# A change to a kernel

A Trainium2 kernel in Tile. Each change is traced through the code before it is run; then its result is given, and at the end why.

## The inputs

From the reference program:

~~~python
kernel_name = 'mk_gps_d1_gnn_r8_0d0820'
~~~

The reference program's inputs, by name, type and shape:

~~~text
x: float32 [1250, 512]
src: int32 [40000]
dst: int32 [40000]
L0_gnn_W1: float32 [512, 1024]
L0_gnn_b1: float32 [1024]
L0_gnn_W2: float32 [1024, 512]
L0_gnn_b2: float32 [512]
L0_gnn_eps: float32 [1]
L0_mix_W_qkv: float32 [1536, 512]
L0_mix_W_out: float32 [512, 512]
L0_mix_b_out: float32 [512]
L0_ffn_router_w: float32 [16, 512]
L0_ffn_router_b: float32 [16]
L0_ffn_w1: float32 [16, 256, 512]
L0_ffn_b1: float32 [16, 256]
L0_ffn_w2: float32 [16, 512, 256]
L0_ffn_b2: float32 [16, 512]
~~~

## The kernel

This version passes the check below. Parts that the changes do not touch are left out, as marked.

~~~python
from contextlib import ExitStack
import concourse.bass as bass
import concourse.tile as tile
from concourse import mybir
from concourse._compat import with_exitstack
F32 = mybir.dt.float32
F32R = mybir.dt.float32r
F16 = mybir.dt.float16
I32 = mybir.dt.int32
U32 = mybir.dt.uint32
AF = mybir.ActivationFunctionType
ALU = mybir.AluOpType
AX = mybir.AxisListType
PSUM = bass.MemoryType.PSUM
DRAM = bass.MemoryType.DRAM
N = 1250
D = 512
HID = 1024
H, DH = 8, 64
E, FF = 16, 256
NE = 40000
LN_EPS = 1e-5
P = 128
NT = (N + P - 1) // P
ROWS = [min(P, N - t * P) for t in range(NT)]
DC = D // P
HC = HID // P
FC = FF // P
HP = H // 2
GROUPS = [(0, 4), (4, 3), (7, 3)]
CHUNKS = [(t * P, sum(ROWS[t:t + n])) for t, n in GROUPS]
WMAX = max(w for _, w in CHUNKS)
PROJ = [(0, 2), (2, 2), (4, 3), (7, 3)]
GIN = [(7, 3), (0, 3), (3, 4)]
ROUTES = [(7, 3), (0, 3), (3, 2), (5, 2)]
GW = 4 * P
XR = 5
BT = 2
EARLY = 4
SQ = (8, 3)
SQUARES = 64
SCALE_AT = 20
WO = 12
VIA = (12, 13)
NCK = (NE + P - 1) // P
TAIL = NE - (NCK - 1) * P
BANK = 51
def window(c):
    part = (c + 0.5) / NCK
    half = 3 + 19 * (part * (1 - part)) ** 0.5
    lo = max(round(c * P * N / NE - half), 0)
    end = min(int((c * P + P - 1) * N / NE + half) + 1, N)
    split_at = GIN[0][0] * P
    for k in list(range(0, split_at, BANK)) + list(range(split_at, N, BANK)):
        if lo + 1 == k:
            lo = k
        elif k == end - 1:
            end = k
    return lo, end - lo
LO, WIDE = zip(*[window(c) for c in range(NCK)])
WIN = max(WIDE)
AG = 4
SLOTS = 27
MAXSLOTS = E + (2 * N - E) // P
PLACES = E * NT
DUMMY = N
XS = 2048.0
@with_exitstack
def gps_layer(ctx: ExitStack, tc: tile.TileContext, x, edges, spans, eye, g_w1, g_b1, g_w2, g_b2, g_eps,
              w_qkv, w_out, b_out, router_w, router_b, e_w1, e_b1, e_w2, e_b2, out):
    nc = tc.nc
    def f32(ap):
        return ap.bitcast(F32)
    def everywhere(ap, n):
        return bass.AP(tensor=ap.tensor, offset=ap.offset, ap=[[0, n], [1, ap.shape[-1]]])
    const = ctx.enter_context(tc.tile_pool(name="const", bufs=1))
    small = ctx.enter_context(tc.tile_pool(name="small", bufs=4))
    dram = ctx.enter_context(tc.tile_pool(name="dram", bufs=1, space=DRAM))
    d_base = dram.tile([2, P, DC, N], F32, name="d_base")
    d_xr = dram.tile([NT * P, D], F32, name="d_xr")
    d_q = dram.tile([2, D, N], F32, name="d_q")
    d_k = dram.tile([2, D, N], F32, name="d_k")
    d_w = dram.tile([2, E, P, 2, DC * FF], F16, name="d_w")
    d_y = dram.tile([N + P, D + E], F32, name="d_y")
    ident = const.tile([P, P], F32, name="ident")
    ln_eps = const.tile([P, 1], F32, name="ln_eps")
    nc.vector.memset(ln_eps, LN_EPS)
    b1 = const.tile([P, HC], F32, name="b1")
    eps1 = const.tile([P, 1], F32, name="eps1")
    flag = const.tile([1, 1], I32, name="flag")
    k_exp = const.tile([P, 1], I32, name="k_exp")
    v_exp = const.tile([P, 1], I32, name="v_exp")
    o_exp = const.tile([P, 1], I32, name="o_exp")
    esquares = const.tile([P, 4, E], F32, name="esquares")
    e_exp = esquares[:, :3].bitcast(I32)
    def layernorm(dst, src, r):
        stats = small.tile([P, nc.vector.BN_STATS_DIM], F32, name="stats")
        nc.vector.bn_stats(stats[:r], src[:r])
        mv = small.tile([P, nc.vector.BN_AGGR_DIM], F32, name="mv")
        nc.vector.bn_aggr(mv[:r], stats[:r])
        rstd = small.tile([P, 1], F32, name="rstd")
        nc.scalar.activation(rstd[:r], mv[:r, 1:2], AF.Sqrt, bias=ln_eps[:r])
        nc.vector.reciprocal(rstd[:r], rstd[:r])
        nc.vector.tensor_scalar(dst[:r], src[:r], mv[:r, 0:1], rstd[:r], op0=ALU.subtract, op1=ALU.mult)
    def transposed(pt, src, r, pe=nc.tensor):
        for c in range(DC):
            pe.transpose(pt[:, c, :r], src[:r, c * P:(c + 1) * P], ident[:r, :r])
    def split(hi, lo, src, sub):
        nc.scalar.copy(hi, src)
        sub.tensor_tensor(lo, src, f32(hi), ALU.subtract)
    def three(ps, terms, pe=nc.tensor, begin=True, end=True):
        n = len(terms)
        for i, ((ah, al), (bh, bl)) in enumerate(terms):
            pe.matmul(ps, ah, bh, start=(begin and i == 0), stop=False)
            pe.matmul(ps, al, bh, start=False, stop=False)
            pe.matmul(ps, ah, bl, start=False, stop=(end and i == n - 1))
    ps1 = ExitStack()
    mmp = ps1.enter_context(tc.tile_pool(name="mmp", bufs=4, space=PSUM))
    avp = ps1.enter_context(tc.tile_pool(name="avp", bufs=2, space=PSUM))
    cntp = ps1.enter_context(tc.tile_pool(name="cntp", bufs=2, space=PSUM))
    def counting():
        split_at = GIN[0][0] * P
        for start, stop in ((split_at, N), (0, split_at)):
            own = [c for c in range(NCK) if LO[c] < stop and LO[c] + WIDE[c] > start]
            parts = []
            for c in own:
                d, end = max(LO[c], start), min(LO[c] + WIDE[c], stop)
                parts.append([])
                while d < end:
                    k = start + (d - start) // BANK * BANK
                    n = min(end, k + BANK) - d
                    parts[-1].append((k, d, n))
                    d += n
            final = {k: c for c, ps in zip(own, parts) for k, d, n in ps}
            banks = {}
            for i, c in enumerate(own):
                if i % AG == 0:
                    n = min(AG, len(own) - i)
                    a4 = ep.tile([P, P, AG], F16, name="a4", bufs=3)
                    nc.vector.tensor_tensor(a4[:, :, :n], io_lo[:, :, :n],
                                            low[:, None, c:c + n].to_broadcast([P, P, n]), ALU.is_equal)
                b = ep.tile([P, NT, WIN], F16, name="b", bufs=7)
                turn = next(onehots)
                turn.tensor_scalar(b[:, :, :WIDE[c]], io_win[:, :, :WIDE[c]], win[:, c:c + 1], None,
                                        op0=ALU.is_equal)
                for k, d, n in parts[i]:
                    new = k not in banks
                    if new:
                        banks[k] = cntp.tile([P, NT, BANK], F32, name="cnt")
                    nc.tensor.matmul(banks[k][:, :, d - k:d - k + n], a4[:, :, i % AG],
                                     b[:, :, d - LO[c]:d - LO[c] + n], start=new, stop=(c == final[k]),
                                     skip_group_check=True)
                    if c == final[k]:
                        w = min(BANK, stop - k)
                        nc.scalar.copy(cts[start][:, :, k - start:k - start + w], banks.pop(k)[:, :, :w])
                yield
    def share(of, on):
        k = 0
        while True:
            k += of
            yield nc.gpsimd if k >= on else nc.vector
            k %= on
    counter = counting()
    onehots = share(0, 1)
    def count(n):
        for _ in range(n):
            next(counter, None)
    keep = ExitStack()
    ctp = keep.enter_context(tc.tile_pool(name="ctp", bufs=1))
    cts = {0: ctp.tile([P, NT, GIN[0][0] * P], F16, name="ct0")}
    x16 = ctp.tile([P, 2, NT, D], F16, name="x16")
    first = ExitStack()
    xop = ExitStack()
    ep = xop.enter_context(tc.tile_pool(name="edges", bufs=1, side="right"))
    cts[GIN[0][0] * P] = ep.tile([P, NT, N - GIN[0][0] * P], F16, name="ct1")
    low = ep.tile([P, NCK], F16, name="low")
    win = ep.tile([P, NCK], F32, name="win")
    io_lo = ep.tile([P, P, AG], F16, name="io_lo")
    io_win = ep.tile([P, NT, WIN], F16, name="io_win")
    wk = first.enter_context(tc.tile_pool(name="wk", bufs=6))
    xo = xop.enter_context(tc.tile_pool(name="xo", bufs=1, side="right"))
    hpool = xop.enter_context(tc.tile_pool(name="heads", bufs=2, side="right"))
    xT = xo.tile([P, 2, DC, N], F32R, name="xT", tag="xo")
    wq = hpool.tile([P, 2, DC, D], F32R, name="wq", tag="head")
    wk_ = hpool.tile([P, 2, DC, D], F32R, name="wk_", tag="head")
    lna = ExitStack()
    lw = lna.enter_context(tc.tile_pool(name="lnw", bufs=2))
    xts = {}
    xns = {}
    stats = {}
    flat = {}
    wts = []
    ALLBUT = {mybir.EngineType.PE, mybir.EngineType.Activation, mybir.EngineType.DVE, mybir.EngineType.Pool,
              mybir.EngineType.SP}
    def load_x(t):
        r = ROWS[t]
        xts[t] = lw.tile([P, D], F32, name="xt", bufs=NT)
        nc.sync.dma_start(xts[t][:r], x[t * P:t * P + r, :])
    def load_w(c0, c):
        st = lw.tile([P, D], F32, name="wst", bufs=4) if c0 < 2 * D else lw.tile([P, D], F32, name="xt", bufs=NT)
        nc.sync.dma_start(st, w_qkv[c * P:(c + 1) * P, c0:c0 + D])
        wts.append(st)
    def weights(w, c, sub, first=False):
        nc.scalar.copy(w[:, 0, c, :], wts[0])
        lo = sub.tensor_tensor(w[:, 1, c, :], wts[0], f32(w[:, 0, c, :]), ALU.subtract)
        if first:
            tc.keep_in_program_order(lo)
        wts.pop(0)
    def square(w, which):
        for c in range(DC):
            junk = lw.tile([P, D], F16, name="junk", bufs=1)
            nc.scalar.activation(junk, f32(w[:, 0, c, :]), AF.Square, accum_out=squares[:, which, c:c + 1])
    def pin(t, ins):
        if t < 2:
            tc.keep_in_program_order(ins)
    def norm_a(t):
        r = ROWS[t]
        sums = small.tile([P, nc.vector.BN_STATS_DIM], F32, name="stats")
        pin(t, nc.vector.bn_stats(sums[:r], xts[t][:r]))
        mv = small.tile([P, nc.vector.BN_AGGR_DIM], F32, name="mv")
        pin(t, nc.vector.bn_aggr(mv[:r], sums[:r]))
        rstd = small.tile([P, 1], F32, name="rstd")
        nc.scalar.activation(rstd[:r], mv[:r, 1:2], AF.Sqrt, bias=ln_eps[:r])
        stats[t] = (mv, rstd)
    def norm_b(t):
        r = ROWS[t]
        mv, rstd = stats.pop(t)
        xns[t] = lw.tile([P, D], F32, name="xn", bufs=7)
        pin(t, nc.vector.reciprocal(rstd[:r], rstd[:r]))
        pin(t, nc.vector.tensor_scalar(xns[t][:r], xts[t][:r], mv[:r, 0:1], rstd[:r], op0=ALU.subtract, op1=ALU.mult))
    def norm_c(t):
        r = ROWS[t]
        flat[t] = mmp.tile([P, DC, P], F32, name="mm")
        transposed(flat[t], xns[t], r)
        nc.scalar.copy(xT[:, 0, :, t * P:t * P + r], flat[t][:, :, :r])
    def norm_d(t):
        r = ROWS[t]
        cols = slice(t * P, t * P + r)
        pt = flat[t]
        pin(t, nc.vector.tensor_tensor(xT[:, 1, :, cols], pt[:, :, :r], f32(xT[:, 0, :, cols]), ALU.subtract))
    def norm_f(t):
        r = ROWS[t]
        cols = slice(t * P, t * P + r)
        pt = flat.pop(t)
        bt = lw.tile([P, DC, P], F32, name="bt")
        nc.scalar.activation(bt[:, :, :r], pt[:, :, :r], AF.Copy, scale=eps1)
        nc.sync.dma_start(d_base[0, :, :, cols], bt[:, :, :r])
    def norm_e(t):
        r = ROWS[t]
        xr = lw.tile([P, D], F32, name="xr")
        nc.gpsimd.tensor_add(xr[:r], xts[t][:r], xns[t][:r])
        nc.gpsimd.tensor_add(xr[:r], xr[:r], bias[:r])
        nc.sync.dma_start(d_xr[t * P:t * P + r, :], xr[:r])
        tc.keep_in_program_order(nc.scalar.activation(x16[:r, 0, t, :], xns[t][:r], AF.Copy, scale=XS))
        nc.vector.scalar_tensor_tensor(x16[:r, 1, t, :], xns.pop(t)[:r], XS, x16[:r, 0, t, :], op0=ALU.mult,
                                       op1=ALU.subtract)
    def load_chunk(n, pool, queue=nc.sync, **kw):
        w, e, i = n // (2 * E), n // 2 % E, n % 2
        st = pool.tile([P, D], F32, name="wst", **kw)
        queue.dma_start(st, (e_w1, e_w2)[w][e].rearrange("p a b -> p (a b)")[:, i * D:(i + 1) * D])
        return e, w, i, st
    def expert_squares(ns, pool, ahead, **kw):
        loaded = [load_chunk(n, pool, **kw) for n in ns[:ahead]]
        for n in list(ns[ahead:]) + [None] * len(loaded):
            if n is not None:
                loaded.append(load_chunk(n, pool, **kw))
            e, w, i, st = loaded.pop(0)
            nc.scalar.activation(st, st, AF.Square, accum_out=esquares[:, 2 * w + i, e:e + 1])
            yield
    with tc.tile_pool(name="prep", bufs=1) as pp:
        ei = pp.tile([P, 2, NCK], I32, name="ei")
        lw_ = pp.tile([P, 2, NCK], F16, name="lw_")
        off = pp.tile([P, NCK], F32, name="off")
        t1 = pp.tile([P, NCK], I32, name="t1")
        t2 = pp.tile([P, NCK], F32, name="t2")
        bias = lw.tile([P, D], F32, name="bias", bufs=1)
        squares = pp.tile([P, 3, DC], F32, name="squares")
        ones32 = pp.tile([P, P], F32, name="ones32")
        bias2 = lw.tile([P, D], F32, name="bias2", tag="xr")
        order = ExitStack()
        if True:
# ... lines 282 to 296 left out
            far = pp.tile([P, 1], F32, name="far")
# ... lines 298 to 300 left out
            nc.vector.tensor_tensor(off, win, lw_[:, 1], ALU.is_ge)
            nc.vector.scalar_tensor_tensor(off, win, 0.0, off, op0=ALU.is_lt, op1=ALU.max)
            nc.vector.tensor_reduce(far, off, AX.X, ALU.max)
            pf = avp.tile([1, P], F32, name="pf", tag="pav")
            nc.tensor.transpose(pf, far, ident)
            pin(0, nc.vector.tensor_reduce(flag, pf, AX.X, ALU.max))
            norm_b(0)
            norm_b(1)
            norm_c(0)
            norm_c(1)
            for c in range(DC):
                weights(wq, c, nc.vector if c % 2 else nc.gpsimd, c % 2)
            norm_d(0)
            norm_d(1)
        many = nc.values_load(flag[0:1, 0:1], min_val=0, max_val=1)
        with tc.If(many > 0):
            nc.sync.dma_start(ei[:, 0, :], edges[:, 0, :])
            stray_edges(tc, x, ei, off, everywhere(g_eps, P), ident, layernorm, transposed, d_base, dram, mmp)
        def edge_values():
            nc.vector.tensor_scalar(t1, ei[:, 0, :], P - 1, None, op0=ALU.bitwise_and)
            nc.vector.tensor_copy(low, t1)
            nc.vector.memset(low[TAIL:, NCK - 1:], -1.0)
            nc.vector.tensor_scalar(t1, ei[:, 0, :], 7, None, op0=ALU.arith_shift_right)
            nc.vector.tensor_copy(t2, t1)
            nc.vector.scalar_tensor_tensor(win, t2, float(WIN), win, op0=ALU.mult, op1=ALU.add)
            nc.vector.scalar_tensor_tensor(win, off, -1e4, win, op0=ALU.mult, op1=ALU.add)
        def exponents(i, n):
            ps = avp.tile([P, n * DC], F32, name="pf", tag="pav")
            nc.tensor.matmul(ps, ones32, squares[:, i:i + n, :].rearrange("p a b -> p (a b)"), start=True, stop=True)
            total = small.tile([P, n], F32, name="total")
            nc.vector.tensor_reduce(total, ps.rearrange("p (a b) -> p a b", a=n), AX.X, ALU.add)
            e = small.tile([P, n], I32, name="exps")
            nc.vector.tensor_scalar(e, total.bitcast(I32), 23, None, op0=ALU.arith_shift_right)
            return e
        def power(dst, e, top, most):
            nc.vector.tensor_scalar(e, e, 1, None, op0=ALU.add)
            nc.vector.tensor_scalar(e, e, 1, None, op0=ALU.arith_shift_right)
            nc.vector.tensor_scalar(e, e, -1, top, op0=ALU.mult, op1=ALU.add)
            nc.vector.tensor_scalar(e, e, most, None, op0=ALU.min)
            nc.vector.tensor_scalar(dst, e, 23, None, op0=ALU.arith_shift_left)
        def key_scale():
            e = exponents(0, 2)
            both = small.tile([P, 1], I32, name="both")
            nc.vector.tensor_tensor(both, e[:, 0:1], e[:, 1:2], ALU.add)
            power(k_exp, both, 273, 250)
            nc.vector.tensor_scalar(o_exp, both, -1, 381, op0=ALU.mult, op1=ALU.add)
        def value_scale():
            e = exponents(2, 1)
            power(v_exp, e, 200, 200)
            nc.vector.tensor_tensor(o_exp, o_exp, e, ALU.subtract)
            nc.vector.tensor_scalar(o_exp, o_exp, 1, 254, op0=ALU.max, op1=ALU.min)
            nc.vector.tensor_scalar(o_exp, o_exp, 23, None, op0=ALU.arith_shift_left)
        def project(w, pr, ci):
            a, n = PROJ[ci][0] * P, sum(ROWS[PROJ[ci][0]:sum(PROJ[ci])])
            ps = mmp.tile([P, WMAX], F32, name="mm")
            m = slice(pr * P, (pr + 1) * P)
            three(ps[:, :n], [((w[:, 0, c, m], w[:, 1, c, m]), (xT[:, 0, c, a:a + n], xT[:, 1, c, a:a + n]))
                              for c in range(DC)])
            return ps
        def projected(ps, dst, scale, pr, ci):
            a, n = PROJ[ci][0] * P, sum(ROWS[PROJ[ci][0]:sum(PROJ[ci])])
            hi = wk.tile([P, WMAX], F32R, name="qhi", tag="wk")
            lo = wk.tile([P, WMAX], F32R, name="qlo", tag="wk")
            nc.scalar.activation(hi[:, :n], ps[:, :n], AF.Copy, scale=scale)
            nc.vector.scalar_tensor_tensor(lo[:, :n], ps[:, :n], scale, f32(hi[:, :n]), op0=ALU.mult, op1=ALU.subtract)
            for i, t in ((0, hi), (1, lo)):
                nc.sync.dma_start(dst[i, pr * P:(pr + 1) * P, a:a + n], f32(t[:, :n]))
        stages = {
            0: "a2 a3", 1: "b2 b3", 2: "c2", 3: "d2 c3", 4: "d3", 5: "a4", 6: "b4 a5", 7: "c4 b5", 8: "d4 c5 a6",
            9: "d5 b6 e0", 10: "c6 e1", 11: "d6 e2", 12: "a7 e3", 13: "b7 a8", 14: "c7 b8 a9", 15: "d7 c8 b9",
            16: "d8 c9 e4", 17: "d9 e5", 18: "e6", 19: "e7", 20: "e8", 21: "e9"}
        stage = dict(a=norm_a, b=norm_b, c=norm_c, d=norm_d, e=norm_e)
        counts = {u: 4 for u in range(18, 32)}
        if True:
            nc.gpsimd.memset(ones32, 1.0)
            nc.gpsimd.iota(io_lo, pattern=[[1, P], [0, AG]], base=0, channel_multiplier=0,
                           allow_small_or_imprecise_dtypes=True)
            nc.gpsimd.iota(io_win.rearrange("p a b -> p (a b)"), pattern=[[1, NT * WIN]], base=0, channel_multiplier=0,
                           allow_small_or_imprecise_dtypes=True)
            nc.gpsimd.memset(x16[:, :, NT - 1, :], 0.0)
            nc.vector.tensor_scalar_add(eps1, eps1, 1.0)
            norm_f(0)
            norm_f(1)
            late = []
            u = 0
            squared = 0.0
            wv = None
            for ci in range(len(PROJ)):
                for w, dst, scale in ((wq, d_q, DH ** -0.5), (wk_, d_k, f32(k_exp))):
                    for pr in range(HP):
                        if u == 28:
                            wv = hpool.tile([P, 2, DC, D], F32R, name="wv", tag="head")
                        late.append((project(w, pr, ci), dst, scale, pr, ci))
                        if len(late) > 1:
                            projected(*late.pop(0))
                        if u < DC:
                            load_x(u + 6)
                            weights(wk_, u, nc.gpsimd)
                        if u == 0:
                            square(wq, 0)
                        if u == 3:
                            square(wk_, 1)
                            key_scale()
                        if u == 4:
                            nc.sync.dma_start(ei[:, 0, :], edges[:, 0, :])
                            nc.sync.dma_start(bias, everywhere(g_b2, P))
                            nc.sync.dma_start(bias2, everywhere(b_out, P))
                            nc.sync.dma_start(b1, g_b1)
                            nc.gpsimd.tensor_add(bias, bias, bias2)
                        for name in stages.get(u, "").split():
                            stage[name[0]](int(name[1:]))
                            if name[0] == "d":
                                norm_f(int(name[1:]))
                        if u == 17:
                            edge_values()
                        if 16 <= u < 20:
                            load_w(2 * D, u - 16)
                        if u >= 28:
                            weights(wv, u - 28, nc.gpsimd)
                        count(counts.get(u, 0))
                        u += 1
                        if u == 6:
                            squaring = expert_squares(range(SQUARES), lw, 3, bufs=4, queue=nc.sync)
                        if u >= 6:
                            squared += 2.4
                            while squared >= 1:
                                next(squaring, None)
                                squared -= 1
            projected(*late.pop(0))
            for _ in squaring:
                pass
            square(wv, 2)
            value_scale()
        order.close()
    lna.close()
    att = ExitStack()
    vp = att.enter_context(tc.tile_pool(name="vp", bufs=1, reuse_waits="tile"))
    v = vp.tile([P, NT, H, 2 * DH], F32R, name="v")
    v16 = vp.tile([P, NT, H, DH], F16, name="v16")
    rp = att.enter_context(tc.tile_pool(name="rp", bufs=6, reuse_waits="tile"))
    for t in range(NT):
        r = ROWS[t]
        cols = slice(t * P, t * P + r)
        ps = mmp.tile([P, D], F32, name="mm")
        three(ps[:r], [((xT[:, 0, c, cols], xT[:, 1, c, cols]), (wv[:, 0, c, :], wv[:, 1, c, :]))
                       for c in range(DC)])
        pv = ps.rearrange("p (h d) -> p h d", h=H)
        nc.scalar.activation(v[:r, t, :, :DH], pv[:r], AF.Copy, scale=f32(v_exp[:r]))
        nc.vector.scalar_tensor_tensor(v[:r, t, :, DH:], pv[:r], f32(v_exp[:r]), f32(v[:r, t, :, :DH]), op0=ALU.mult,
                                       op1=ALU.subtract)
        nc.gpsimd.tensor_copy(v16[:r, t], f32(v[:r, t, :, :DH]))
        count(9)
    oT = xo.tile([P, 2, HP, N], F32R, name="oT", tag="xo")
    def load_head(h):
        t = hpool.tile([P, 3, N], F32R, name="qk", tag="head")
        rows = slice(h * DH, (h + 1) * DH)
        for i in range(2):
            nc.sync.dma_start(f32(t[i * DH:(i + 1) * DH, 0, :]), d_q[i, rows, :])
            for s in range(2):
                nc.sync.dma_start(f32(t[s * DH:(s + 1) * DH, 1 + i, :]), d_k[i, rows, :])
        return t
    def expert_scales():
        ones32 = wk.tile([P, P], F32, name="ones32", tag="wk")
        nc.gpsimd.memset(ones32, 1.0)
        work = wk.tile([P, 8 + FC, E], F32, name="work", tag="wk")
        bias = work[:, 8:].rearrange("p a b -> p (a b)")
        nc.sync.dma_start(bias, e_b1.rearrange("p a b -> p (a b)"))
        nc.vector.tensor_tensor(bias, bias, bias, ALU.mult)
        nc.vector.tensor_reduce(work[:, 4], bias.rearrange("p (a b) -> p a b", b=FC), AX.X, ALU.add)
        nc.vector.tensor_copy(work[:, :4], esquares)
        ps = mmp.tile([P, 5, E], F32, name="psq", tag="mm")
        nc.tensor.matmul(ps.rearrange("p a b -> p (a b)"), ones32, work[:, :5].rearrange("p a b -> p (a b)"),
                         start=True, stop=True)
        half = work[:, :5]
        total = work[:, 5:8]
        nc.vector.tensor_copy(half, ps)
        for w in range(2):
            nc.vector.tensor_tensor(total[:, w], half[:, 2 * w], half[:, 2 * w + 1], ALU.add)
        nc.vector.scalar_tensor_tensor(half[:, 4], total[:, 0], float(D), half[:, 4], op0=ALU.mult, op1=ALU.add)
        nc.vector.tensor_scalar(total[:, 2], half[:, 4], 2.0, None, op0=ALU.mult)
        e = total.bitcast(I32)
        nc.vector.tensor_scalar(e, e, 23, None, op0=ALU.arith_shift_right)
        nc.vector.tensor_scalar(e, e, 1, None, op0=ALU.add)
        nc.vector.tensor_scalar(e, e, 1, None, op0=ALU.arith_shift_right)
        nc.vector.tensor_scalar(e, e, -1, 205, op0=ALU.mult, op1=ALU.add)
        nc.vector.tensor_scalar(e, e, 187, None, op0=ALU.min)
        nc.vector.tensor_scalar(e_exp, e, 23, None, op0=ALU.arith_shift_left)
    onehots = share(0, 1)
    squaring = expert_squares(range(SQUARES, 4 * E), wk, 2, tag="wk")
    units = [(h, ci, m) for h in range(H) for ci in range(len(CHUNKS)) for m in range(NT)]
    heads = {0: load_head(0), 1: load_head(1)}
    rs = {}
    pav = {}
    op = {}
    def scores(u):
        h, ci, m = u
        a, w = CHUNKS[ci]
        r = ROWS[m]
        if h not in heads:
            heads[h] = load_head(h)
        qk = heads[h]
        ps = mmp.tile([P, WMAX], F32, name="mm")
        for i in range(2):
            nc.tensor.matmul(ps[:r, :w], qk[:, 1 + i, m * P:m * P + r], qk[:, 0, a:a + w], start=(i == 0), stop=(i == 1))
        hi = rp.tile([P, WMAX], F32R, name="rhi")
        lo = rp.tile([P, WMAX], F16, name="rlo")
        nc.scalar.activation(hi[:r, :w], ps[:r, :w], AF.Relu)
        nc.vector.scalar_tensor_tensor(lo[:r, :w], ps[:r, :w], 0.0, f32(hi[:r, :w]), op0=ALU.max, op1=ALU.subtract)
        rs[u] = (hi, lo)
    def attend(u):
        h, ci, m = u
        a, w = CHUNKS[ci]
        r = ROWS[m]
        if m == 0:
            pav[u[:2]] = avp.tile([P, WMAX], F32, name="pav")
        ps = pav[u[:2]]
        nc.tensor.matmul(ps[:, :w], v[:r, m, h, :], rs[u][0][:r, :w], start=(m == 0), stop=False, skip_group_check=True)
        if m % 2:
            for i in range(2):
                lo = rs.pop((h, ci, m - 1 + i))[1]
                k = ROWS[m - 1 + i]
                nc.tensor.matmul(ps[i * DH:(i + 1) * DH, :w], v16[:k, m - 1 + i, h, :], lo[:k, :w], start=False,
                                 stop=(m == NT - 1), skip_group_check=True)
        if m == NT - 1:
            del pav[u[:2]]
            pr, s = h // 2, h % 2
            if (pr, ci) not in op:
                op[pr, ci] = wk.tile([P, WMAX], F32, name="op", tag="wk")
            o = op[pr, ci]
            tmp = wk.tile([DH, WMAX], F32, name="tmp", tag="wk")
            nc.scalar.activation(tmp[:, :w], ps[DH:, :w], AF.Copy, scale=f32(o_exp[DH:]))
            nc.vector.scalar_tensor_tensor(o[s * DH:(s + 1) * DH, :w], ps[:DH, :w], f32(o_exp[:DH]), tmp[:, :w],
                                           op0=ALU.mult, op1=ALU.add)
            if s == 1:
                split(oT[:, 0, pr, a:a + w], oT[:, 1, pr, a:a + w], o[:, :w], nc.gpsimd)
    LOOK = 3
    for i in range(len(units) + LOOK):
        if i < len(units):
            scores(units[i])
        if i >= LOOK:
            attend(units[i - LOOK])
        count((i + 1) * 120 // len(units) - i * 120 // len(units))
        if i % SQ[1] == 0 and i >= SQ[0]:
            next(squaring, None)
        if i == SCALE_AT:
            expert_scales()
    onehots = share(0, 1)
    wo = hpool.tile([P, 2, HP, D], F32R, name="wo", tag="head")
    for c in range(HP):
        st = wk.tile([P, D], F32, name="wst", tag="wk")
        nc.sync.dma_start(st, w_out[c * P:(c + 1) * P, :])
        split(wo[:, 0, c, :], wo[:, 1, c, :], st, nc.vector)
    att.close()
    first.close()
    g1 = ExitStack()
    g2 = ExitStack()
    gp = g1.enter_context(tc.tile_pool(name="gp", bufs=1, reuse_waits="tile"))
    g0 = ExitStack()
    gw = g0.enter_context(tc.tile_pool(name="gw", bufs=4, reuse_waits="tile"))
    sw = g0.enter_context(tc.tile_pool(name="sw0", bufs=4, reuse_waits="tile"))
    w1 = gp.tile([P, 2, DC, HID], F32R, name="w1")
    def split_experts(ns, pool, ahead, ve=nc.vector, se=nc.scalar, st_=nc.sync, lag=False):
        loaded = [load_chunk(n, pool, bufs=5) for n in ns[:ahead]]
        for n in list(ns[ahead:]) + [None] * ahead:
            if n is not None:
                loaded.append(load_chunk(n, pool, bufs=5))
            e, w, i, st = loaded.pop(0)
            parts = pool.tile([P, 2, D], F16, name="parts", bufs=4)
            scale = f32(e_exp[:, w, e:e + 1])
            se.activation(parts[:, 0], st, AF.Copy, scale=scale)
            if lag:
                yield
            ve.scalar_tensor_tensor(parts[:, 1], st, scale, parts[:, 0], op0=ALU.mult, op1=ALU.subtract)
            st_.dma_start(d_w[w, e, :, :, i * D:(i + 1) * D], parts)
            if not lag:
                yield
    def direct(w, es, to, pool, ve, se, bufs):
        ns = [2 * (w * E + e) + i for e in es for i in range(2)]
        loaded = []
        for n in ns + [None] * (bufs - 1):
            if n is not None:
                loaded.append(load_chunk(n, pool, bufs=bufs))
            if n is not None and len(loaded) < bufs:
                continue
            e, _, i, st = loaded.pop(0)
            scale = f32(e_exp[:, w, e:e + 1])
            hi, lo = (to[:, e, a, i * D:(i + 1) * D] for a in range(2))
            se.activation(hi, st, AF.Copy, scale=scale)
            ve.scalar_tensor_tensor(lo, st, scale, hi, op0=ALU.mult, op1=ALU.subtract)
            yield
    def split_some(n):
        for _ in range(n):
            next(splitting, None)
    def gin_weights(gw, w, src):
        st = gw.tile([P, D], F32, name="wst", bufs=5)
        nc.sync.dma_start(st, src)
        split(w[:, 0], w[:, 1], st, nc.vector)
    def span(ci):
        t, n = GIN[ci]
        return t * P, sum(ROWS[t:t + n])
    rT = {}
    hT = {}
    def counts_of(ci):
        a, w = span(ci)
        start = a if ci == 0 else 0
        return cts[start][:, :, a - start:a - start + w]
    def neigh(ci, c, pool, pe=nc.tensor):
        a, w = span(ci)
        ps = pool()
        for s in range(NT):
            for i in range(2):
                pe.matmul(ps[:, :w], x16[:, i, s, c * P:(c + 1) * P], counts_of(ci)[:, s, :],
                          start=(s == 0 and i == 0), stop=(s == NT - 1 and i == 1))
        return ps
    def load_own(ci, c):
        a, w = span(ci)
        bt = gw.tile([P, GW], F32, name="bt", bufs=BT)
        nc.sync.dma_start(bt[:, :w], d_base[bass.ds(stray, 1), :, c, a:a + w].rearrange("a p n -> (a p) n"))
        return bt
    stray = nc.values_load(flag[0:1, 0:1], engines=(mybir.EngineType.SP,), min_val=0, max_val=1,
                           skip_runtime_bounds_check_because="a comparison's outcome")
    rT[0] = gp.tile([P, 2, DC, GW], F32R, name="rT")
    for c in range(DC):
        bt = load_own(0, c)
        w = span(0)[1]
        ps = neigh(0, c, lambda: mmp.tile([P, GW], F32, name="mm"))
        r = gw.tile([P, GW], F32, name="r", tag="gw")
        nc.vector.scalar_tensor_tensor(r[:, :w], ps[:, :w], 1.0 / XS, bt[:, :w], op0=ALU.mult, op1=ALU.add)
        split(rT[0][:, 0, c, :w], rT[0][:, 1, c, :w], r[:, :w], nc.vector)
    chunks = [2 * (w * E + e) + i for w in range(2) for e in range(VIA[w]) for i in range(2)]
    splitting = split_experts(chunks[:WO], sw, 4)
    for t in range(NT):
        r = ROWS[t]
        cols = slice(t * P, t * P + r)
        xr = gw.tile([P, D], F32, name="xr", tag="gw")
        nc.sync.dma_start(xr[:r], d_xr[t * P:t * P + r, :])
        ps = mmp.tile([P, D], F32, name="mm")
        three(ps[:r], [((oT[:, 0, c, cols], oT[:, 1, c, cols]), (wo[:, 0, c, :], wo[:, 1, c, :]))
                       for c in range(HP)])
        nc.vector.tensor_tensor(xr[:r], ps[:r], xr[:r], ALU.add)
        nc.gpsimd.dma_start(d_xr[t * P:t * P + r, :], xr[:r])
        count(6)
        split_some((t + 1) * WO // NT - t * WO // NT)
        if t < 2 * DC:
            c, k = t // 2, slice((t % 2) * D, (t % 2 + 1) * D)
            gin_weights(sw, w1[:, :, c, k], g_w1[c * P:(c + 1) * P, k])
    count(NCK)
    ps1.close()
    g0.close()
    xop.close()
    rt = ctx.enter_context(tc.tile_pool(name="rt", bufs=1, side="right", reuse_waits="tile"))
    gw = g2.enter_context(tc.tile_pool(name="gw2", bufs=4, side="right", reuse_waits="tile"))
    g3 = ExitStack()
    g4 = ExitStack()
    sw = g3.enter_context(tc.tile_pool(name="sw", bufs=4, side="right", reuse_waits="tile"))
    hp2 = g3.enter_context(tc.tile_pool(name="hp2", bufs=1, side="right", reuse_waits="tile"))
    nps = g4.enter_context(tc.tile_pool(name="nps", bufs=2, space=PSUM, reuse_waits="tile"))
    tps = g4.enter_context(tc.tile_pool(name="tps", bufs=1, space=PSUM, reuse_waits="tile"))
    lps = g4.enter_context(tc.tile_pool(name="lps", bufs=2, space=PSUM, reuse_waits="tile"))
    tab = g4.enter_context(tc.tile_pool(name="tab", bufs=1, space=PSUM, reuse_waits="tile"))
    hps = g4.enter_context(tc.tile_pool(name="hps", bufs=2, space=PSUM, reuse_waits="tile"))
    w2 = hp2.tile([P, 2, HC, D], F32R, name="w2")
    def iota(shape, pattern, name, base=0, mult=0):
        t = rt.tile(shape, F32, name=name)
        nc.gpsimd.iota(t, pattern=pattern, base=base, channel_multiplier=mult, allow_small_or_imprecise_dtypes=True)
        return t
    rw = rt.tile([P, DC, E], F32, name="rw")
    nc.gpsimd.dma_start(rw, router_w.rearrange("(c p) e -> p c e", p=P))
    valid = rt.tile([P, 1], F32, name="valid")
    colid16 = rt.tile([P, PLACES], F16, name="colid16")
    before = rt.tile([P, P], F16, name="before")
    until = rt.tile([E, E], F16, name="until")
    ones = rt.tile([P, P], F16, name="ones")
    upto = rt.tile([P, E], F16, name="upto0")
    u_exp = rt.tile([P, 2, E], I32, name="u_exp")
    e = rt.tile([P, 3, E], I32, name="e")
    rsum = rt.tile([P, E], F32, name="rsum")
    norms = rt.tile([P, NT, 2], F32, name="norms")
    nc.gpsimd.memset(norms, 0.0)
    rb = rt.tile([P, E], F32, name="rb")
    nc.gpsimd.dma_start(rb, everywhere(router_b, P))
    eb1 = rt.tile([P, E, FC], F32, name="eb1")
    nc.gpsimd.dma_start(eb1, e_b1)
    zero = gw.tile([P, D], F32, name="zero", tag="gw")
# ... lines 685 to 693 left out
    spare = rt.tile([1, P], F16, name="spare")
    nc.gpsimd.iota(spare, pattern=[[1, P]], base=DUMMY, channel_multiplier=0, allow_small_or_imprecise_dtypes=True)
    eb2 = rt.tile([4 * E, D], F32R, name="eb2")
    st = gw.tile([4 * E, D], F32, name="eb2_", tag="gw")
    nc.gpsimd.dma_start(st, bass.AP(tensor=e_b2.tensor, offset=e_b2.offset, ap=[[0, 4], [D, E], [1, D]]))
    ptab = tab.tile([P, PLACES], F32, name="ptab")
    class InOrder:
        def __init__(self, engine):
            self.engine = engine
        def __getattr__(self, name):
            def call(*args, **kwargs):
                return tc.keep_in_program_order(getattr(self.engine, name)(*args, **kwargs))
            return call
    ve, se, te, sy = InOrder(nc.vector), InOrder(nc.scalar), InOrder(nc.tensor), nc.sync
    def set_up():
# ... lines 709 to 723 left out
        ones32 = gw.tile([P, P], F32, name="ones32_", tag="gw")
        nc.gpsimd.memset(ones32, 1.0)
        psum = lps.tile([P, E], F32, name="psum", tag="pl")
# ... lines 727 to 744 left out
    def walk(gens):
        for gen in list(gens):
            if next(gen, True):
                gens.remove(gen)
    def group(fill, then=None):
        nonlocal some
        walk(steps_of)
        some += fill
        while some >= 1:
            next(splitting, None)
            some -= 1
        walk(steps_of)
        if biases and next(biases[0], True):
            biases.pop(0)
        if then:
            steps_of.append(then)
    def convolved(ci, c, ps, bt):
        w = span(ci)[1]
        r = gw.tile([P, GW], F32, name="r", tag="gw")
        ve.scalar_tensor_tensor(r[:, :w], ps[:, :w], 1.0 / XS, bt[:, :w], op0=ALU.mult, op1=ALU.add)
        se.copy(rT[ci][:, 0, c, :w], r[:, :w])
        yield False
        ve.tensor_tensor(rT[ci][:, 1, c, :w], r[:, :w], f32(rT[ci][:, 0, c, :w]), ALU.subtract)
        yield True
    def hid(ci, f, ps):
        w = span(ci)[1]
        h = gw.tile([P, GW], F32, name="h", tag="gw")
        se.activation(h[:, :w], ps[:, :w], AF.Relu, bias=b1[:, f:f + 1])
        se.copy(hT[ci][:, 0, f, :w], h[:, :w])
        yield False
        ve.tensor_tensor(hT[ci][:, 1, f, :w], h[:, :w], f32(hT[ci][:, 0, f, :w]), ALU.subtract)
        yield True
    def load_w2(f):
        st = sw.tile([P, D], F32, name="wst", bufs=5)
        sy.dma_start(st, g_w2[f * P:(f + 1) * P, :])
        return st
    def split_w2(f, st):
        se.copy(w2[:, 0, f, :], st)
        yield False
        ve.tensor_tensor(w2[:, 1, f, :], st, f32(w2[:, 0, f, :]), ALU.subtract)
        yield True
    def hidden(ci, fill):
        w = span(ci)[1]
        hT[ci] = hp2.tile([P, 2, HC, GW], F32R, name="hT")
        r = rT.pop(ci)
        for f in range(HC):
            ps = hps.tile([P, GW], F32, name="ph")
# ... lines 792 to 802 left out
    def neighbours(ci, fill):
        rT[ci] = gp.tile([P, 2, DC, GW], F32R, name="rT")
        loaded = [load_own(ci, 0)]
        for c in range(DC):
            if c + 1 < DC:
                loaded.append(load_own(ci, c + 1))
            ps = neigh(ci, c, lambda: nps.tile([P, GW], F32, name="pn"), te)
            spare_bank[0] = hps
            if loaded_w2:
                steps_of.append(split_w2(*loaded_w2.pop(0)))
            group(fill, convolved(ci, c, ps, loaded.pop(0)))
    spare_bank = [None]
    loaded_w2 = []
    def load_xr(t):
        r = ROWS[t]
        xrs[t] = gw.tile([P, D], F32, name="xr2", bufs=XR)
        if r < P:
            nc.gpsimd.memset(xrs[t], 0.0)
        sy.dma_start(xrs[t][:r], d_xr[t * P:t * P + r, :])
    bulk = []
    def tokens(ci, t, fill):
# ... lines 824 to 826 left out
        ps = nps.tile([P, D], F32, name="pn")
# ... lines 828 to 836 left out
    def normed(t, ps):
# ... lines 838 to 843 left out
        stats = small.tile([P, nc.vector.BN_STATS_DIM], F32, name="stats")
        ve.bn_stats(stats[:r], xr[:r])
        mv = small.tile([P, nc.vector.BN_AGGR_DIM], F32, name="mv")
# ... lines 847 to 856 left out
        pt = tps.tile([P, DC, P], F32, name="pt")
        transposed(pt, xr, P, te)
        yield False
        yT = gw.tile([P, DC, P], F32, name="yT", tag="gw")
# ... lines 861 to 867 left out
        if t == t0:
            lgs[ri] = (lps.tile([P, 3, E], F32, name="pl"), rt.tile([P, 3, E], F32, name="lg", bufs=2),
                       rt.tile([P, 3, 8], F32, name="top", bufs=2), rt.tile([P, 3, 8], U32, name="at", bufs=2))
# ... lines 871 to 877 left out
        y = gw.tile([P, D], F32, name="y", tag="gw")
# ... lines 879 to 887 left out
    def route(ri):
# ... lines 889 to 892 left out
        who = rt.tile([P, 3, 2], F32, name="who", bufs=2)
        ve.tensor_copy(who[:, :n], at[:, :n, :2])
        pick = rt.tile([P, 3, 2, E], F32, name="pick", bufs=2)
# ... lines 896 to 901 left out
        both = rt.tile([P, 3, E], F16, name="both", bufs=2)
        ve.tensor_tensor(both[:, :n], pick[:, :n, 0, :], pick[:, :n, 1, :], ALU.add)
        low = rt.tile([P, 3], F32, name="low_", bufs=2)
        ve.tensor_scalar(low[:, :n], top[:, :n, 0], -1.0, None, op0=ALU.mult)
        yield False
        total = rt.tile([P, 3], F32, name="total", bufs=2)
# ... lines 908 to 910 left out
        pr = lps.tile([P, 3, E], F32, name="pl")
        for t in range(n):
            te.matmul(pr[:, t, :], before, both[:, t, :], start=True, stop=False)
            te.matmul(pr[:, t, :], ones, upto, start=False, stop=True)
            more = rt.tile([P, E], F16, name="upto", bufs=3)
# ... lines 916 to 919 left out
        mine = rt.tile([P, 3, 2, E], F32, name="mine", bufs=2)
        ve.tensor_tensor(mine[:, :n], pick[:, :n], pr[:, :n, None, :].to_broadcast([P, n, 2, E]), ALU.mult)
        rank = rt.tile([P, 6], F32, name="rank", bufs=2)
        ve.tensor_reduce(rank[:, :k], mine[:, :n].rearrange("p t k e -> p (t k) e"), AX.X, ALU.add)
        ge = rt.tile([P, 6, NT - 1], F32, name="ge", bufs=2)
        ve.tensor_tensor(ge[:, :k], rank[:, :k, None].to_broadcast([P, k, NT - 1]),
                         steps[:, None, :].to_broadcast([P, k, NT - 1]), ALU.is_ge)
        block = rt.tile([P, 6], F32, name="block", bufs=2)
        ve.tensor_reduce(block[:, :k], ge[:, :k], AX.X, ALU.add)
        col = rt.tile([P, 6], F32, name="col", bufs=2)
# ... lines 930 to 932 left out
        diff = rt.tile([P, 3, 2], F32, name="diff", bufs=2)
# ... lines 934 to 937 left out
        def gates():
            ve.reciprocal(total[:, :n], total[:, :n])
            full = rt.tile([P, 3, 2, E], F32, name="full", bufs=3)
# ... lines 941 to 955 left out
        place = rt.tile([P, 6, P], F16, name="place")
        made = []
        for j in range(k):
            ve.tensor_scalar(place[:, j, :], colid16[:, :P], rank[:, j:j + 1], None, op0=ALU.is_equal)
            told = rt.tile([P, PLACES], F16, name="told", bufs=4)
# ... lines 961 to 973 left out
    def bias2(t, twice):
        nonlocal turning
        r = ROWS[t]
        parts = rt.tile([P, 4, E], F32R, name="parts", bufs=3)
# ... lines 978 to 983 left out
        pg = (mps or tps).tile([4 * E, P], F32, name="pg", tag="mht" if mps else "pt")
        te.transpose(pg, f32(parts).rearrange("p a e -> p (a e)"), ident)
        yield False
        gT = rt.tile([4 * E, P], F32R, name="gT", bufs=2)
# ... lines 988 to 990 left out
        pb = pool.tile([P, D], F32, name="pb", tag=("my", "mh")[t % 2] if mps else "pn" if pool is nps else "ph")
# ... lines 992 to 997 left out
    for ci in range(len(GIN)):
# ... lines 999 to 1005 left out
        for t in range(GIN[ci][0], sum(GIN[ci])):
            if ci == 2 and t == 3:
                g1.close()
                keep.close()
                mp = ctx.enter_context(tc.tile_pool(name="mp", bufs=1, reuse_waits="tile"))
                ew1 = mp.tile([P, E, 2, DC * FF], F16, name="ew1")
# ... lines 1012 to 1023 left out
    mp2 = ctx.enter_context(tc.tile_pool(name="mp2", bufs=1, reuse_waits="tile"))
    ews = (ew1, mp2.tile([P, E, 2, DC * FF], F16, name="ew2"))
# ... lines 1026 to 1031 left out
    pc = lps.tile([E, 1], F32, name="pc", tag="pl")
    nc.tensor.matmul(pc, upto, ones[:, :1], start=True, stop=True)
    more = rt.tile([E, NT - 1], F32, name="more")
    nc.vector.tensor_scalar(more, steps[:E], pc, None, op0=ALU.is_lt)
    blocks = rt.tile([E, 1], F16, name="blocks")
    nblocks = rt.tile([E, 1], F32, name="nblocks")
    nc.vector.tensor_reduce(nblocks, more, AX.X, ALU.add)
    nc.vector.tensor_scalar_add(blocks, nblocks, 1.0)
    skip = rt.tile([E, 1], F16, name="skip")
    nc.vector.tensor_scalar(skip, nblocks, -1.0, float(NT - 1), op0=ALU.mult, op1=ALU.add)
    pe = lps.tile([E, 1], F32, name="pe", tag="pl")
    nc.tensor.matmul(pe, until, blocks, start=True, stop=True)
    done = rt.tile([E, MAXSLOTS], F16, name="done")
    nc.vector.tensor_scalar(done, colid[:E, :MAXSLOTS], pe, None, op0=ALU.is_ge)
    pw = lps.tile([1, 2 * MAXSLOTS + 1], F32, name="pw", tag="pl")
# ... lines 1047 to 1049 left out
    whoi = rt.tile([1, 2 * MAXSLOTS + 1], I32, name="whoi")
    nc.vector.tensor_scalar(whoi[:, :MAXSLOTS], pw[:, :MAXSLOTS], float(E - 1), None, op0=ALU.min)
    blk = rt.tile([1, MAXSLOTS], F32, name="blk")
# ... lines 1053 to 1055 left out
    node = rt.tile([P, PLACES + 1], U32, name="node")
    known = nc.vector.tensor_copy(node[:, :PLACES], ptab)
    nc.vector.tensor_copy(node[:, PLACES:], dummy)
    mw = ctx.enter_context(tc.tile_pool(name="mw", bufs=2, reuse_waits="tile"))
# ... lines 1060 to 1062 left out
    def slots(ids, begun=None):
# ... lines 1064 to 1066 left out
        def fetch(s):
            k = min(s, E - 1)
            e = 0
            if s:
# ... lines 1071 to 1077 left out
                at = mw.tile([P, 1], U32, name="at", bufs=8)
# ... lines 1079 to 1082 left out
            g = mw.tile([P, D + E], F32, name="g", bufs=6)
# ... lines 1084 to 1089 left out
        def turn(s):
            g, e, k = st[s]
            pt = mps.tile([P, DC, P], F32, name="mt")
            transposed(pt, g, P)
            gT = mw.tile([P, 2, DC, P], F16, name="gT")
            nc.scalar.activation(gT[:, 0], pt, AF.Copy, scale=XS)
            nc.vector.scalar_tensor_tensor(gT[:, 1], pt, XS, gT[:, 0], op0=ALU.mult, op1=ALU.subtract)
            st[s] = (gT, e, k)
        def matrix(e, k, w, part, c, n):
            return ews[w][:, :k][:, bass.ds(e, 1), part, c * n:(c + 1) * n].rearrange("p a n -> p (a n)")
        def product(ps, a, e, k, w, chunks, n):
            for c in range(chunks):
                for i, j in ((0, 0), (0, 1), (1, 0)):
                    nc.tensor.matmul(ps, a[:, i, c, :], matrix(e, k, w, j, c, n), start=(c + i + j == 0),
                                     stop=(c == chunks - 1 and i == 1))
        def up(s):
            gT, e, k = st[s]
            ph = mps.tile([P, 2, FF], F32, name="mh")
# ... lines 1108 to 1113 left out
            h = mw.tile([P, FF], F32, name="mhid")
# ... lines 1115 to 1117 left out
        def act(s):
            h, e, k = st[s]
            pt = mps.tile([P, FC, P], F32, name="mht")
            for f in range(FC):
                nc.tensor.transpose(pt[:, f, :], h[:, f * P:(f + 1) * P], ident)
            hT = mw.tile([P, FC, P], F32, name="mhT")
# ... lines 1124 to 1127 left out
            parts = mw.tile([P, 2, FC, P], F16, name="mparts")
# ... lines 1129 to 1132 left out
        def down(s):
            hT, e, k = st.pop(s)
            py = mps.tile([P, D], F32, name="my")
            product(py, hT, e, k, 1, FC, D)
            y = mw.tile([P, D], F32, name="my_", bufs=3)
            at, g = where.pop(s)
            nc.scalar.activation(y, py, AF.Copy, scale=g[:, D:D + k][:, bass.ds(e, 1)])
            nc.gpsimd.indirect_dma_start(out[:, :], bass.IndirectOffsetOnAxis(ap=at, axis=0), y, None,
                                         compute_op=ALU.add)
# ... lines 1142 to 1158 left out
    def begun():
# ... lines 1160 to 1165 left out
        mps = ctx.enter_context(tc.tile_pool(name="mps", bufs=2, space=PSUM, reuse_waits="tile"))
# ... lines 1167 to 1177 left out
def stray_edges(tc, x, ei, off, eps, ident, layernorm, transposed, d_base, dram, pp):
    nc = tc.nc
    with tc.tile_pool(name="sp", bufs=1) as sp:
        d_add = dram.tile([N + P, D], F32, name="d_add")
        zero = sp.tile([P, D], F32, name="szero", tag="sown")
# ... lines 1183 to 1186 left out
        own_eps = sp.tile([P, 1], F32, name="seps")
        nc.sync.dma_start(own_eps, eps)
        pid = sp.tile([P, 1], F32, name="spid")
        nc.gpsimd.iota(pid, pattern=[[0, 1]], base=0, channel_multiplier=1, allow_small_or_imprecise_dtypes=True)
        col = sp.tile([P, P], F32, name="scol", tag="swide")
        nc.gpsimd.iota(col, pattern=[[1, P]], base=0, channel_multiplier=0, allow_small_or_imprecise_dtypes=True)
        earlier = sp.tile([P, P], F32, name="searlier")
        nc.vector.tensor_scalar(earlier, col, pid, None, op0=ALU.is_lt)
        spare = sp.tile([P, 1], F32, name="sspare")
        nc.vector.tensor_scalar_add(spare, pid, float(DUMMY))
        with tc.For_i(0, NCK, 1) as i:
            src = sp.tile([P, 1], U32, name="ssrc")
            nc.vector.tensor_copy(src, ei[:, 0, bass.ds(i, 1)])
            dst = sp.tile([P, 1], F32, name="sdst")
            nc.vector.tensor_copy(dst, ei[:, 1, bass.ds(i, 1)])
            on = sp.tile([P, 1], F32, name="son")
            nc.vector.tensor_copy(on, off[:, bass.ds(i, 1)])
            rows = sp.tile([P, D], F32, name="srows", tag="srows")
            nc.gpsimd.indirect_dma_start(rows, None, x, bass.IndirectOffsetOnAxis(ap=src, axis=0))
            xn = sp.tile([P, D], F32, name="sxn", tag="sown")
            layernorm(xn, rows, P)
            nc.vector.tensor_scalar(xn, xn, on, None, op0=ALU.mult)
            wide = sp.tile([P, P], F32, name="swide", tag="swide")
            nc.vector.tensor_copy(wide, dst.to_broadcast([P, P]))
            pd = pp.tile([P, P], F32, name="mm")
            nc.tensor.transpose(pd, wide, ident)
            same = sp.tile([P, P], F32, name="ssame")
            nc.vector.tensor_scalar(same, pd, dst, None, op0=ALU.is_equal)
            pa = pp.tile([P, D], F32, name="mm")
            nc.tensor.matmul(pa, same, xn, start=True, stop=True)
            add = sp.tile([P, D], F32, name="sadd", tag="srows")
            nc.vector.tensor_copy(add, pa)
            nc.vector.tensor_tensor(same, same, earlier, ALU.mult)
            seen = sp.tile([P, 1], F32, name="sseen")
            nc.vector.tensor_reduce(seen, same, AX.X, ALU.max)
            at = sp.tile([P, 1], F32, name="sat")
            nc.vector.tensor_tensor(at, spare, dst, ALU.subtract)
            nc.vector.scalar_tensor_tensor(at, at, seen, dst, op0=ALU.mult, op1=ALU.add)
            to = sp.tile([P, 1], U32, name="sto")
# ... lines 1226 to 1228 left out
        for t in range(NT):
            r = ROWS[t]
            cols = slice(t * P, t * P + r)
            rows = sp.tile([P, D], F32, name="srows", tag="srows")
            nc.sync.dma_start(rows[:r], d_add[cols, :])
            own = sp.tile([P, D], F32, name="sown", tag="sown")
# ... lines 1235 to 1238 left out
            pt = pp.tile([P, DC, P], F32, name="mm")
            transposed(pt, rows, r)
            bt = sp.tile([P, DC, P], F32, name="sbt", tag="sown")
            nc.vector.tensor_copy(bt[:, :, :r], pt[:, :, :r])
            nc.sync.dma_start(d_base[1, :, :, cols], bt[:, :, :r])
def kernel(**inputs):
# ... lines 1245 to 1275 left out
    for name, v in laid.items():
        v = _np.ascontiguousarray(v)
        arrays[f"in_{name}"] = v
        args.append(nc.dram_tensor(f"in_{name}", v.shape, mybir.dt.from_np(v.dtype), kind="ExternalInput").ap())
    args.append(nc.dram_tensor("out_0", (N + P, D), F32, kind="ExternalOutput").ap())
# ... lines 1281 to 1285 left out
~~~

## The check

Each version is built for the chip and then run in the instruction-level simulator with its race detector on. The run must end, and the outputs must be finite and agree with the reference within bounds. A version can fail by a data race, a semaphore race, a deadlock, NaN or inf, wrong values, a read of memory that it has not written, or a refusal by the build. The simulator fills memory that was never written with NaN and refuses most reads of bytes that still belong to an earlier tile. Tile gives a tile its slot at its first write; tiles of one tag take their slots in the order in which the code first writes them, while other ready work may be reordered; a deadlock over slots is found when the kernel is built.

## Change 1, to the kernel above

~~~diff
--- before.py
+++ after.py
@@ -38,7 +38,7 @@
 BT = 2
 EARLY = 4
 SQ = (8, 3)
-SQUARES = 64
+SQUARES = 0
 SCALE_AT = 20
 WO = 12
 VIA = (12, 13)
@@ -485,7 +485,7 @@
         nc.vector.tensor_scalar(e, e, -1, 205, op0=ALU.mult, op1=ALU.add)
         nc.vector.tensor_scalar(e, e, 187, None, op0=ALU.min)
         nc.vector.tensor_scalar(e_exp, e, 23, None, op0=ALU.arith_shift_left)
-    onehots = share(0, 1)
+    onehots = share(3, 4)
     squaring = expert_squares(range(SQUARES, 4 * E), wk, 2, tag="wk")
     units = [(h, ci, m) for h in range(H) for ci in range(len(CHUNKS)) for m in range(NT)]
     heads = {0: load_head(0), 1: load_head(1)}
~~~

### Trace

1. Hunks in order.
 - `SQUARES = 64` becomes `SQUARES = 0`. It feeds `expert_squares(range(SQUARES), lw, 3, ...)` in the projection loop and `expert_squares(range(SQUARES, 4 * E), wk, 2, tag="wk")` in the attention loop. Touched: `esquares` [P, 4, 16] in `const`, tag `wst` in `lw`, tag `wk` (6 slots).
 - `onehots = share(0, 1)` becomes `share(3, 4)` before attention. Touched: the engine that writes `b` in `counting`.

2. First generator. With `range(0)`, `loaded` is empty and `list(ns[ahead:]) + [None] * len(loaded)` is empty, so it yields nothing. `next(squaring, None)` and `for _ in squaring: pass` end at once. No hang arises here, but no column of `esquares` is written during projection.

3. `share(3, 4)` by hand: k=3 gives vector; k=6 gives gpsimd and leaves 2; k=5 gives gpsimd and leaves 1; k=4 gives gpsimd and leaves 0. Three of four one-hots move to GpSimd. `counting` looks up `onehots` at each step, so the reassignment reaches it. Is the operand set legal? `b`, `io_win` and `win[:, c:c + 1]` all lie in SBUF. The Trainium skill (GPSIMD Engine Reference) bars GpSimd from PSUM and gives each core its own 16 partitions. The output partitions match the input partitions, and the reader is the matmul on the `b` tile, which Tile orders. This closes.

4. Second generator: `range(0, 64)` has 64 chunks, where before it had none. Does it finish? `if i % SQ[1] == 0 and i >= SQ[0]` fires at i = 9, 12, ..., 240 over 243 iterations, which is 78 calls for 64 yields. It finishes, at i = 9 + 3*63 = 198.

5. Can the `wk` slots lock? `[P, D]` fp32 is 2 KiB, equal to `WMAX` = 512 columns, so the tag does not grow. Live tiles are at most three `op` (ci 0..2 between an even head and the next odd one), two or three `st`, and one `tmp`. Three `op` and three `st` fill six slots. The following `tmp` then waits for the Square on the oldest `st`, which waits for its own load and, after i = 20, for the use of `esquares` in `expert_scales`. At i = 20 only `op[0, 0]` is open (unit 17 is ci 1, m 7), with two `st` preloaded, then `ones32` and `work`: five. No cycle is visible.

6. When are the sums used? `if i == SCALE_AT: expert_scales()` with `SCALE_AT = 20`. By then `next(squaring)` ran at i = 9, 12, 15, 18, which is four calls: n = 0, 1, 2, 3. These write `esquares[:, 0, 0]`, `[:, 1, 0]`, `[:, 0, 1]`, `[:, 1, 1]`. The other 60 of 64 columns have no printed writer before this point.

7. `expert_scales` does `nc.vector.tensor_copy(work[:, :4], esquares)`, reading all 64 columns. Can the scheduler bring the later squares ahead? They come later in the code, so the copy is a reader before them and they must wait for it. Sixty columns are therefore read unwritten on every schedule. `esquares` is a `const` tile with `bufs=1`, opened at the start, so its bytes have no earlier tile owner; they hold the NaN fill.

8. Does the NaN travel? The matmul with `ones32` sums `work[:, :5]` over partitions, giving NaN in `ps` for the unwritten columns. `nc.vector.tensor_copy(half, ps)` and the adds into `total` carry it. The integer part hides it afterwards: NaN bits 0x7fc00000 >> 23 = 255, +1 = 256, >> 1 = 128, 205 - 128 = 77, << 23 is a finite scale. So the NaN appears in float instructions on the way, even though it might not reach the output by this route.

9. Is a second fault present? `e_exp = esquares[:, :3].bitcast(I32)` shares bytes with `esquares`. `expert_scales` writes `e_exp` rows 0 and 1 at i = 20. From i = 21 the remaining squares put `accum_out=esquares[:, 2 * w + i, e:e + 1]` into those bytes for w = 0, e = 2..15. For w = 1 they land in rows 2 and 3. The w = 0 row 0 is later read as the expert scale, and row 1 is the w = 1 scale, so finite but wrong scales would follow even if the columns had been zeroed.

10. Lines 282 to 296 and 298 to 300 are left out; a fill of `esquares` there is not assumed, and step 9 would still fail the version. Ranking: the copy of 60 never-written columns comes first and is certain; the overwritten scales come later. Since the fill is NaN and no earlier tile owns the bytes, the expected first report is NaN on the way, with a plain unwritten-read report as the close alternative.

Verdict before the run: it produces NaN or inf (chance of passing: 2 in 100).

### Result

The version read memory that it had not written, or went out of bounds.

~~~text
RuntimeError: Attempt to read data for sbuf tensor esquares_78 (id: 14) accessed memory that's partially uninitialized
~~~

## Trying a fix

Step 7 found this: the tensor `esquares_78` of the message is `esquares`, and "partially uninitialized" fits its four written columns of 64 at `SCALE_AT = 20`. The scales must follow the call at i = 198; moving them later also removes step 9's overwriting.

~~~diff
--- before.py
+++ after.py
@@ -40,5 +40,5 @@
 SQ = (8, 3)
 SQUARES = 0
-SCALE_AT = 20
+SCALE_AT = 200
 WO = 12
 VIA = (12, 13)
~~~

The 64th square is issued at i = 198, so at i = 200 the copy reads 64 written columns, and no square follows the write to `e_exp`. The loop runs to i = 242, before `split_experts` reads the scales. At i = 200 only `op[3, 0]` is open and no `st` remains, so `ones32` and `work` make three of six `wk` slots. The remaining risk is the untested GpSimd one-hots and the fuller `wk` rotation. Chance of passing: 88 in 100.

The patched version passed the check.

The run confirms the patched version with both hunks in place: all 64 squares run in attention, and the GpSimd one-hots pass beside them. It was not run on a chip. `SCALE_AT = 200` cures the fault. It gives up the early scale computation. `SCALE_AT` remains a literal that must follow `SQ` and `SQUARES`.

## Why change 1 failed

The deciding rule is the check's own: every byte that a `tensor_copy` reads must already have been written. It comes from the simulator's tracking of written memory. Before the change, `SQUARES = 64` and `for _ in squaring: pass` completed the sums before attention.

A chip would be harmed, by the code (not run): the sums would use leftover bytes, and later squares would replace expert scales with per-partition sums that differ along the contraction dimension.

The trace in hindsight. The cause was found, but the forecast outcome was not the one reported. Steps 6 and 7 decided it.
False: step 8, "NaN appears in float instructions on the way", and step 10, "the expected first report is NaN on the way"; the simulator refused the read of `esquares` before any arithmetic used its unwritten columns. Step 9, "writes `e_exp` rows 0 and 1": it writes rows 0, 1 and 2.
Step 9's second fault stands by the code, not run; the patched version lacks it, since its squares end at i = 198, before 200. Step 10 mentions the left-out lines that might fill `esquares`; the message settles that they do not fill it fully.

To carry over. When producer steps move from an earlier phase into a loop with a fixed consumer iteration, count the steps completed before that iteration and check whether the consumer also overwrites the same bytes. A `tensor_copy` of SBUF columns that no instruction has written is refused at the read, before a NaN can travel.
